# A change to a kernel

A Trainium2 kernel in raw Bass. Each change is traced through the code before it is run; then its result is given, and at the end why.

## The inputs

From the reference program:

~~~python
kernel_name = 'mk_adj_ffn_d1_adj_r2_e8e964'
~~~

The reference program's inputs, by name, type and shape:

~~~text
x: float32 [32, 256, 128]
adj: float32 [32, 256, 256]
nodemask: float32 [32, 256]
L0_gnn_W: float32 [128, 128]
L0_gnn_b: float32 [128]
L0_gnn_a1: float32 [128]
L0_gnn_a2: float32 [128]
L0_gnn_att_b: float32 []
L0_ffn_gate_w: float32 [128, 16]
L0_ffn_gate_b: float32 [16]
L0_ffn_w1: float32 [16, 128, 256]
L0_ffn_b1: float32 [16, 256]
L0_ffn_w2: float32 [16, 256, 128]
L0_ffn_b2: float32 [16, 128]
L0_ffn_gamma: float32 [128]
L0_ffn_beta: float32 [128]
~~~

## The kernel

This version passes the check below. Parts that the changes do not touch are left out, as marked.

~~~python
from contextlib import ExitStack
import concourse.bass as bass
from concourse import mybir
F32 = mybir.dt.float32
BF16 = mybir.dt.bfloat16
I32 = mybir.dt.int32
U32 = mybir.dt.uint32
ALU = mybir.AluOpType
ACT = mybir.ActivationFunctionType
AX = mybir.AxisListType.X
P = 128
D = 128
GRAPHS, NODES = 32, 256
TPG = NODES // P
PAIRS = GRAPHS // 2
RSQRT_BITS = 0x5F3759DF
TPP = 2 * TPG
TILES = GRAPHS * TPG
TOKENS = GRAPHS * NODES
XCHUNKS = ((0, 4), (4, 16), (16, 32), (32, 48), (48, 64))
TPX = max(hi - lo for lo, hi in XCHUNKS)
EXPERTS, HID, TOPK = 16, 256, 2
assert EXPERTS == PAIRS
FC = HID // P
BT = 256
TPB = BT // P
IN_RING = 8
RING = 4
NBLK = -(-(TOKENS * TOPK // BT + EXPERTS) // IN_RING) * IN_RING
BTURNS = NBLK // IN_RING
CAP = TOKENS + BT
PAD_ROW = EXPERTS * CAP
TO, WEIGHT, FIRST = D, D + 1, D + 2
RW = D + 3
B1, B2, W2 = HID, HID + FC, HID + FC + D
WCOLS = W2 + FC * D
HA = D + 2
GT = 4
GROUPS = TILES // GT
CRING = 4
CTURNS = GROUPS // CRING
DVE_FROM = 3
LOOP_FROM, LOOP_TO = 4, PAIRS - 2
SCATTERS = TPP * TOPK
EPS = 1e-5
def begun(turn, ago=1):
    return not isinstance(turn, int) or turn >= ago
def valid(pair):
    return not isinstance(pair, int) or 0 <= pair < PAIRS
def build(nc, x, adj, nodemask, gnn_w, gnn_b, gnn_a1, gnn_a2, att_b, gate_w, gate_b, experts, gamma, beta, out):
    ctx = ExitStack()
    with ctx:
        def sb(name, shape, dt=F32):
            return ctx.enter_context(nc.sbuf_tensor(name, shape, dt))
        def sem(name):
            return ctx.enter_context(nc.semaphore(name))
        sorted_x = nc.dram_tensor("sorted_x", (PAD_ROW + BT, RW), F32, kind="Internal").ap()
        token_y = nc.dram_tensor("token_y", (TOKENS * TOPK, D), F32, kind="Internal").ap()
        ident = sb("ident", [P, P])
        before = sb("before", [P, P], BF16)
        ones = sb("ones", [P, P], BF16)
        ones_f = sb("ones_f", [P, P])
# ... lines 63 to 67 left out
        neg_half = sb("neg_half", [P, TPX])
        eps_t = sb("eps_t", [P, 1])
        w_raw = sb("w_raw", [D, D])
        mask_rows = sb("mask_rows", [TILES, P])
        vec = sb("vec", [P, 4])
        a1_bc = sb("a1_bc", [P, P])
        w_aug = sb("w_aug", [P, HA])
        u1_bc = sb("u1_bc", [P, P])
        h_bias = sb("h_bias", [1, HA])
        att_b_sb = sb("att_b_sb", [1, 1])
        gate_w_sb = sb("gate_w_sb", [D, EXPERTS])
        gate_b_bc = sb("gate_b_bc", [P, EXPERTS])
        gamma_bc = sb("gamma_bc", [P, D])
        beta_bc = sb("beta_bc", [P, D])
        mask_t = sb("mask_t", [P, TILES])
        mask_sq = sb("mask_sq", [P, TILES])
        xmid = sb("xmid", [P, TILES, D])
# ... lines 85 to 91 left out
        xnT = sb("xnT", [P, TPP * P])
# ... lines 93 to 96 left out
        st2 = sb("st2", [P, TPP, 6])
        mv2 = sb("mv2", [P, TPP, 2])
        rs2 = sb("rs2", [P, 2, TPP])
        var_eps = sb("var_eps", [P, 2, TPP])
        bits = sb("bits", [P, 2, TPP], I32)
        newton = sb("newton", [P, 4, TPP])
        lead = sb("lead", [P, TPP])
        xrow = sb("xrow", [P, 2, TOPK, TPP, RW])
        xn2 = sb("xn2", [P, TPP, D])
        xn2T = sb("xn2T", [P, TPP * P])
        logits = sb("logits", [P, TPP, EXPERTS])
        m8 = sb("m8", [P, TPP, 8])
        i8 = sb("i8", [P, TPP, 8], U32)
        onehot = sb("onehot", [P, TPP, TOPK, EXPERTS])
# ... lines 111 to 137 left out
        psum = ctx.enter_context(nc.psum_tensor("psum", [P, 8, 512], F32))
        xT_ps, adjT_ps, h_ps, s1_ps, agg_ps, route_ps = (
            psum[:, 0, :], psum[:, 1:3, :], psum[:, 3, :], psum[:, 4, :], psum[:, 5:7, :], psum[:, 7, :])
        agg_v = agg_ps[:, :, 0:TPG * (D + 1)].rearrange("p g (t c) -> p g t c", c=D + 1)
        h_v = h_ps[:, 0:TPG * HA].rearrange("p (t c) -> p t c", c=HA)
        gate_v = route_ps[:, 0:TPP * EXPERTS].rearrange("p (t e) -> p t e", e=EXPERTS)
        rank_v = route_ps[:, TPP * EXPERTS:2 * TPP * EXPERTS].rearrange("p (t e) -> p t e", e=EXPERTS)
        total_v = route_ps[:, 2 * TPP * EXPERTS:(2 * TPP + 1) * EXPERTS]
        weights_in, consts_in, late_in, w2_in = (
            sem("weights_in"), sem("consts_in"), sem("late_in"), sem("w2_in"))
        const_done = sem("const_done")
        pool_step, dve_step = sem("pool_step"), sem("dve_step")
        setup_pe, setup_dve = sem("setup_pe"), sem("setup_dve")
        x_in = [sem(f"x_in{c}") for c in range(len(XCHUNKS))]
        adj_in_s = [sem(f"adj_in{p}") for p in range(2)]
        stats1, rstd1_done, xn_done = sem("stats1"), sem("rstd1_done"), sem("xn_done")
        xT_done, xT_copied = sem("xT_done"), sem("xT_copied")
# ... lines 155 to 159 left out
        x2T_done, x2T_copied, gate_done = sem("x2T_done"), sem("x2T_copied"), sem("gate_done")
# ... lines 161 to 175 left out
        def free_after(i, slot):
            return 16 * SCATTERS * ((i - slot) // 2)
        x_v = x.rearrange("g (t p) c -> p (g t) c", p=P)
        out_v = out.rearrange("g (t p) c -> p (g t) c", p=P)
        adj_v = adj.rearrange("g (t p) n -> g p t n", p=P)
        token_v = token_y.rearrange("(t p k) c -> p t k c", p=P, k=TOPK)
        block = ctx.enter_context(nc.Block())
        @block.sync
        def _(sp):
            for dst, src in ((w_raw[:, :], gnn_w), (vec[:, 0:1], gnn_a1.rearrange("(p a) -> p a", a=1)),
                             (vec[:, 1:2], gnn_a2.rearrange("(p a) -> p a", a=1)),
                             (vec[:, 2:3], gnn_b.rearrange("(p a) -> p a", a=1)),
                             (h_bias[:, 0:D], gnn_b.rearrange("(a c) -> a c", a=1)),
                             (att_b_sb[:, :], att_b.rearrange("(a c) -> a c", a=1))):
                sp.dma_start(dst, src).then_inc(weights_in, 16)
            sp.dma_start(mask_rows[:, :], nodemask.rearrange("g (t p) -> (g t) p", p=P)).then_inc(consts_in, 16)
            def load_adj(i):
                for p in range(2):
                    if begun(i):
                        sp.wait_ge(adjT_g, 2 * i + p - 1)
                    sp.dma_start(adj_in[:, p, :, :], adj_v[2 * i + p, :, :, :]).then_inc(adj_in_s[p], 16)
            def load_w2(e):
                sp.dma_start(w2[:, bass.ds(e, 1), :], experts[bass.ds(e, 1), :, W2:WCOLS].rearrange("a p c -> p a c")
                             ).then_inc(w2_in, 16)
            load_adj(0)
            for dst, src in ((gate_w_sb[:, :], gate_w), (gate_b_bc[:, :], gate_b.partition_broadcast(P)),
                             (gamma_bc[:, :], gamma.partition_broadcast(P)),
                             (beta_bc[:, :], beta.partition_broadcast(P))):
                sp.dma_start(dst, src).then_inc(late_in, 16)
            load_w2(0)
            with sp.Fori(1, PAIRS) as i:
                load_adj(i)
                load_w2(i)
            sp.dma_start(sorted_x[PAD_ROW:PAD_ROW + BT, :].rearrange("(p t) c -> p t c", t=TPB),
                         pad_rows[:, :, :]).then_inc(filled, 16)
            sp.wait_ge(fill_done, 1)
            for e in range(0, EXPERTS, 2):
                row = sp.value_load(fill_row[0:1, e:e + 1], min_val=0, max_val=PAD_ROW - BT)
                sp.dma_start(sorted_x[bass.ds(row, BT), :].rearrange("(p t) c -> p t c", t=TPB),
                             pad_rows[:, :, :]).then_inc(filled, 16)
            sp.wait_ge(table_done, 1)
            def load_block(k, q):
                b = k * IN_RING + q
# ... lines 219 to 237 left out
            for q in range(RING):
                sp.wait_ge(yb_out[q], 16 * TPB * NBLK // RING)
            def load_group(k, q):
                g = k * CRING + q
                if begun(k):
                    sp.wait_ge(added, g - CRING + 1)
                sp.dma_start(got[:, q, :, :, :], token_v[:, bass.ds(g * GT, GT), :, :]).then_inc(got_in[q], 16)
            for q in range(CRING):
                load_group(0, q)
# ... lines 247 to 249 left out
            for q in range(CRING):
                sp.wait_ge(res_out[q], 16 * CTURNS)
        @block.gpsimd
        def _(pool):
            g = nc.gpsimd
            g.memset(ident[:, :], 0.0).then_inc(pool_step, 1)
            g.memset(before[:, :], 1.0).then_inc(pool_step, 1)
            g.memset(pad_rows[:, :, :], 0.0).then_inc(pool_step, 1)
            g.memset(ones[:, :], 1.0).then_inc(const_done, 1)
            g.memset(ones_f[:, :], 1.0).then_inc(const_done, 1)
            g.memset(neg_half[:, :], -0.5).then_inc(const_done, 1)
            g.memset(eps_t[:, :], EPS).then_inc(const_done, 1)
            for k in range(TOPK):
                g.memset(xrow[:, :, k, :, FIRST], 1.0 - k).then_inc(const_done, 1)
            pool.wait_ge(pool_step, 3)
            g.affine_select(out=ident[:, :], in_=ident[:, :], compare_op=ALU.not_equal, fill=1.0, base=0,
                            pattern=[[-1, P]], channel_multiplier=1).then_inc(const_done, 1)
            g.affine_select(out=before[:, :], in_=before[:, :], compare_op=ALU.is_gt, fill=0.0, base=0,
                            pattern=[[1, P]], channel_multiplier=-1).then_inc(const_done, 1)
            for dst, pattern, base, by_partition in (
                    (iota_e[:, :], [[1, EXPERTS]], 0, 0), (iota_p[:, :], [[0, 1]], 0, 1),
                    (first_row[:, :], [[CAP, EXPERTS]], 0, 0), (result_row[:, :, :], [[1, TOPK], [2 * P, TILES]], 0, 2),
                    (pad_rows[:, :, TO], [[2, TPB]], 2 * TOKENS, 2 * TPB)):
                g.iota(dst, pattern=pattern, base=base, channel_multiplier=by_partition,
                       allow_small_or_imprecise_dtypes=True).then_inc(const_done, 1)
            def rstd1_of(c):
                lo, hi = XCHUNKS[c]
                pool.wait_ge(stats1, c + 1)
                g.tensor_scalar(rs1[:, lo:hi], mv1[:, lo:hi, 1], EPS, None, ALU.add).then_inc(pool_step, 1)
                g.tensor_scalar(shift1[:, 0, lo:hi], mv1[:, lo:hi, 0], -1.0, None, ALU.mult).then_inc(pool_step, 1)
                pool.wait_ge(pool_step, 3 + 3 * c + 2)
# ... lines 281 to 284 left out
            def scatter(slot):
                for t in range(TPP):
                    for k in range(TOPK):
                        pool.indirect_dma_start(
                            sorted_x, bass.IndirectOffsetOnAxis(ap=rows[:, slot, t, k:k + 1], axis=0),
                            xrow[:, slot, k, t, :], None).then_inc(scattered[slot], 16)
            def turn(i, slot):
                pool.wait_ge(xrow_done, i + 1)
                pool.wait_ge(rows_done, i + 1)
                pool.sem_inc(pool_passed, 1)
                scatter(slot)
# ... lines 296 to 308 left out
            def finish(k, q):
                i = k * CRING + q
                pool.wait_ge(z_done, i + 1)
                g.tensor_tensor(z[:, q, :, :], z[:, q, :, :], gamma_bc[:, None, :].broadcast_to([P, GT, D]), ALU.mult
                                ).then_inc(scaled, 1)
                if begun(k):
                    pool.wait_ge(res_out[q], 16 * k)
                pool.wait_ge(scaled, i + 1)
                g.tensor_tensor(res[:, q, 0:DVE_FROM, :], z[:, q, 0:DVE_FROM, :], xmid[:, bass.ds(i * GT, DVE_FROM), :],
                                ALU.add).then_inc(res_done, 1)
            for q in range(CRING):
                finish(0, q)
            with pool.Fori(1, CTURNS) as k:
                for q in range(CRING):
                    finish(k, q)
        @block.scalar
        def _(act):
            def load_x(c):
                lo, hi = XCHUNKS[c]
                act.dma_start(xmid[:, lo:hi, :], x_v[:, lo:hi, :]).then_inc(x_in[c], 16)
            load_x(0)
            act.wait_ge(weights_in, 16 * 6)
            load_x(1)
            def norm1(i):
                act.wait_ge(rstd1_done, i + 1)
                if begun(i):
                    act.wait_ge(xT_done, i)
                for t in range(TPP):
                    tile = bass.ds(i * TPP + t, 1)
                    last = act.activation(xn[:, t, :], xmid[:, tile, :].rearrange("p a c -> p (a c)"), ACT.Identity,
                                          bias=shift1[:, 1, tile], scale=rstd1[:, tile])
                last.then_inc(xn_done, 1)
            def transposed2(i):
                act.wait_ge(x2T_done, i + 1)
                if begun(i):
                    act.wait_ge(gate_done, i)
                act.copy(xn2T[:, :], xT_ps).then_inc(x2T_copied, 1)
            def keep(i, slot):
                if begun(i, 2):
                    act.wait_ge(scattered[slot], free_after(i, slot))
                act.copy(xrow[:, slot, :, :, TO], result_row[:, :, bass.ds(i * TPP, TPP)])
                act.copy(xrow[:, slot, :, :, 0:D], xn2[:, None, :, :].broadcast_to([P, TOPK, TPP, D])).then_inc(x_kept, 1)
            def weigh(i, slot):
                act.wait_ge(chosen_done, i + 1)
                for k in range(TOPK):
                    last = act.activation(xrow[:, slot, k, :, WEIGHT], lead[:, :], ACT.Sigmoid, scale=1.0 - 2.0 * k)
                last.then_inc(xrow_done, 1)
            def transposed(i):
                act.wait_ge(xT_done, i + 1)
                if begun(i):
                    act.wait_ge(h_g, 2 * i)
                act.copy(xnT[:, :], xT_ps).then_inc(xT_copied, 1)
            def keep_h(i, p, slot):
                act.wait_ge(h_g, 2 * i + p + 1)
                if begun(i, 2):
                    act.wait_ge(agg_g, 2 * i + p - 3)
                act.copy(h_sb[:, slot, p, :, :], h_v).then_inc(h_sb_g, 1)
            def sigmoids(i, slot):
                act.wait_ge(s1_done, i + 1)
# ... lines 368 to 375 left out
            def norm2(i):
                act.wait_ge(rstd2_done, i + 1)
                if begun(i):
                    act.wait_ge(x2T_done, i)
                    act.wait_ge(x_kept, i)
                for t in range(TPP):
                    last = act.activation(xn2[:, t, :], xmid[:, bass.ds(i * TPP + t, 1), :].rearrange("p a c -> p (a c)"),
                                          ACT.Identity, bias=rs2[:, 1, t:t + 1], scale=rs2[:, 0, t:t + 1])
                last.then_inc(xn2_done, 1)
            def turn(m, slot):
                if valid(m + 1):
                    keep_h(m + 1, 0, 1 - slot)
                if valid(m - 2):
                    transposed2(m - 2)
                if valid(m + 2):
                    norm1(m + 2)
                if valid(m + 1):
                    keep_h(m + 1, 1, 1 - slot)
                    sigmoids(m + 1, 1 - slot)
                if valid(m + 2):
                    transposed(m + 2)
                if valid(m - 2):
                    keep(m - 2, slot)
                if valid(m - 1):
                    norm2(m - 1)
                if valid(m - 2):
                    weigh(m - 2, slot)
            act.wait_ge(const_done, 13)
            norm1(0)
            for c in range(2, len(XCHUNKS)):
                load_x(c)
            transposed(0)
            for m in range(-1, LOOP_FROM):
                turn(m, m % 2)
# ... lines 410 to 439 left out
            def deviation(k, q):
                act.wait_ge(y_done, k * CRING + q + 1)
                act.activation(rs3[:, q, 0, :], mv3[:, q, :, 1], ACT.Sqrt, bias=eps_t[:, :]).then_inc(std_done, 1)
# ... lines 443 to 452 left out
            def store_group(k, q):
                g = k * CRING + q
                act.wait_ge(res_done, g + 1)
                act.wait_ge(dve_added, g + 1)
                act.dma_start(out_v[:, bass.ds(g * GT, GT), :], res[:, q, :, :]).then_inc(res_out[q], 16)
# ... lines 458 to 472 left out
        def _(dve):
            v = nc.vector
            steps = [0]
            def step(instruction):
                instruction.then_inc(dve_step, 1)
                steps[0] = steps[0] + 1
                return steps[0]
            def setup():
                dve.wait_ge(weights_in, 16 * 6)
                v.tensor_copy(a1_bc[:, :], vec[:, 0:1].broadcast_to([P, P])).then_inc(setup_dve, 1)
                v.tensor_tensor(vec[:, 3:4], vec[:, 0:1], vec[:, 1:2], ALU.add).then_inc(setup_dve, 1)
                v.memset(h_bias[:, D:D + 1], 1.0).then_inc(setup_dve, 1)
                v.memset(w_aug[:, D:D + 1], 0.0).then_inc(setup_dve, 1)
                dve.wait_ge(const_done, 13)
                step(v.tensor_copy(count[:, :], first_row[:, :]))
                dve.wait_ge(setup_pe, 1)
                n = step(v.tensor_copy(mask_t[:, :], psum[:, 1, 0:TILES]))
                v.tensor_copy(w_aug[:, 0:D], psum[:, 0, 0:P]).then_inc(setup_dve, 1)
                v.tensor_copy(w_aug[:, D + 1:D + 2], psum[:, 0, P:P + 1]).then_inc(setup_dve, 1)
                v.tensor_copy(u1_bc[:, :], psum[:, 0, 2 * P:3 * P]).then_inc(setup_dve, 1)
                v.tensor_tensor(h_bias[:, D + 1:D + 2], psum[0:1, 0, P + 1:P + 2], att_b_sb[:, :], ALU.add
                                ).then_inc(setup_dve, 1)
                dve.wait_ge(dve_step, n)
                step(v.tensor_tensor(mask_sq[:, :], mask_t[:, :], mask_t[:, :], ALU.mult))
            def stats_of(c):
                lo, hi = XCHUNKS[c]
                dve.wait_ge(x_in[c], 16)
                if c:
                    dve.wait_ge(stats1, c)
                for t in range(lo, hi):
                    n = step(v.bn_stats(st1[:, t - lo, :], xmid[:, t, :]))
                dve.wait_ge(dve_step, n)
                for t in range(lo, hi):
                    last = v.bn_aggr(mv1[:, t, :], st1[:, t - lo, :])
                last.then_inc(stats1, 1)
            def attend(i, p, t):
                if t == 0:
                    dve.wait_ge(adjT_g, 2 * i + p + 1)
                    dve.wait_ge(sig_g, 2 * i + p + 1)
                last = v.scalar_tensor_tensor(
                    out=att[:, p, t, :], in0=adjT_ps[:, p, t * NODES:(t + 1) * NODES],
                    scalar=mask_t[:, bass.ds((2 * i + p) * TPG + t, 1)], in1=sig[:, p, t, :], op0=ALU.mult, op1=ALU.mult)
                if t == TPG - 1:
                    last.then_inc(att_g, 1)
            def by_graph(cols, i):
                return cols[:, bass.ds(i * TPP, TPP)].rearrange("p (g t) -> p g t", t=TPG)
            def row_numbers(i):
                dve.wait_ge(rank_done, i + 1)
                return step(v.tensor_tensor(row_of[:, :, :], rank_v, count[:, None, :].broadcast_to([P, TPP, EXPERTS]),
                                            ALU.add))
            def pick(n):
                dve.wait_ge(dve_step, n)
                v.tensor_tensor(count[:, :], count[:, :], total_v, ALU.add).then_inc(ranks_used, 1)
                return step(v.tensor_tensor(picked[:, :, :, :], onehot[:, :, :, :],
                                            row_of[:, :, None, :].broadcast_to([P, TPP, TOPK, EXPERTS]), ALU.mult))
            def place(i, slot, n):
                if begun(i, 2):
                    dve.wait_ge(scattered[slot], free_after(i, slot))
                dve.wait_ge(dve_step, n)
                with nc.allow_low_precision(reason="whole numbers below 2**24 are summed in float32, then stored as int32"):
                    v.tensor_reduce(rows[:, slot, :, :], picked[:, :, :, :], axis=AX, op=ALU.add).then_inc(rows_done, 1)
            def residual_and_place(m, slot):
                i, res, put, now = m - 1, valid(m - 1), valid(m - 3), valid(m)
                if res:
                    dve.wait_ge(agg_g, 2 * i + 2)
                    n = step(v.tensor_tensor(den[:, 0, :, :], agg_v[:, :, :, D], by_graph(mask_t, i), ALU.mult))
                if res:
                    dve.wait_ge(dve_step, n)
                    n = step(v.tensor_scalar(den[:, 1, :, :], den[:, 0, :, :], 1e-8, None, ALU.add))
                if res:
                    dve.wait_ge(dve_step, n)
                    n = step(v.reciprocal(den[:, 2, :, :], den[:, 1, :, :]))
                if now:
                    attend(m, 0, 0)
                if res:
                    dve.wait_ge(dve_step, n)
                    n = step(v.tensor_tensor(den[:, 3, :, :], den[:, 2, :, :], by_graph(mask_sq, i), ALU.mult))
                if put:
                    r = row_numbers(m - 3)
                if res:
                    dve.wait_ge(dve_step, n)
                    for t in range(TPP):
                        row = xmid[:, bass.ds(i * TPP + t, 1), :].rearrange("p a c -> p (a c)")
                        ins = v.scalar_tensor_tensor(out=row, in0=agg_v[:, t // TPG, t % TPG, 0:D],
                                                     scalar=den[:, 3, t // TPG, t % TPG:t % TPG + 1],
                                                     in1=row, op0=ALU.mult, op1=ALU.add)
                    ins.then_inc(xmid_done, 1)
                if put:
                    r = pick(r)
                if now:
                    attend(m, 0, 1)
                if put:
                    place(m - 3, slot, r)
            def variance_and_attention(m):
                i, var, now, n = m - 1, valid(m - 1), valid(m), None
                if var:
                    dve.wait_ge(xmid_done, i + 1)
                    dve.sem_inc(dve_passed, 1)
                    for t in range(TPP):
                        n = step(v.bn_stats(st2[:, t, :], xmid[:, bass.ds(i * TPP + t, 1), :].rearrange("p a c -> p (a c)")))
                if now:
                    attend(m, 1, 0)
                if var:
                    dve.wait_ge(dve_step, n)
                    dve.sem_inc(dve_passed, 1)
                    for t in range(TPP):
                        n = step(v.bn_aggr(mv2[:, t, :], st2[:, t, :]))
                if now:
                    attend(m, 1, 1)
                if var:
                    dve.wait_ge(dve_step, n)
                    n = step(v.tensor_scalar(var_eps[:, 0, :], mv2[:, :, 1], EPS, None, ALU.add))
                    step(v.tensor_scalar(var_eps[:, 1, :], mv2[:, :, 1], EPS, -0.5, ALU.add, ALU.mult))
                return n
            def half_bits(n):
                dve.wait_ge(dve_step, n)
                return step(v.tensor_scalar(bits[:, 0, :], var_eps[:, 0, :].bitcast(I32), 1, None, ALU.arith_shift_right))
            def first_guess(n):
                dve.wait_ge(dve_step, n)
                return step(v.tensor_scalar(bits[:, 1, :], bits[:, 0, :], -1.0, float(RSQRT_BITS), ALU.mult, ALU.add))
            guesses = [bits[:, 1, :].bitcast(F32), newton[:, 2, :], newton[:, 3, :], rs2[:, 0, :]]
            def square(k, n):
                dve.wait_ge(dve_step, n)
                return step(v.tensor_tensor(newton[:, 0, :], guesses[k], guesses[k], ALU.mult))
            def times_variance(n):
                dve.wait_ge(dve_step, n)
                return step(v.tensor_tensor(newton[:, 1, :], newton[:, 0, :], var_eps[:, 1, :], ALU.mult))
            def better_guess(k, n):
                dve.wait_ge(dve_step, n)
                return step(v.scalar_tensor_tensor(out=guesses[k + 1], in0=newton[:, 1, :], scalar=1.5, in1=guesses[k],
                                                   op0=ALU.add, op1=ALU.mult))
            def shift2(n):
                dve.wait_ge(dve_step, n)
                v.scalar_tensor_tensor(out=rs2[:, 1, :], in0=mv2[:, :, 0], scalar=-1.0, in1=rs2[:, 0, :],
                                       op0=ALU.mult, op1=ALU.mult).then_inc(rstd2_done, 1)
            def gate_logits(i):
                dve.wait_ge(gate_done, i + 1)
                n = step(v.tensor_tensor(logits[:, :, :], gate_v, gate_b_bc[:, None, :].broadcast_to([P, TPP, EXPERTS]),
                                         ALU.add))
                return n
            def largest(n):
                dve.wait_ge(dve_step, n)
                dve.sem_inc(dve_passed, 1)
                for t in range(TPP):
                    n = step(v.max(m8[:, t, :], logits[:, t, :]))
                return n
            def which(i, n):
                dve.wait_ge(dve_step, n)
                dve.sem_inc(dve_passed, 1)
                for t in range(TPP):
                    n = step(v.max_index(i8[:, t, :], m8[:, t, :], logits[:, t, :]))
                if begun(i):
                    dve.wait_ge(xrow_done, i)
                v.tensor_tensor(lead[:, :], m8[:, :, 0], m8[:, :, 1], ALU.subtract)
                return n
            def one_hot(n):
                dve.wait_ge(dve_step, n)
                return step(v.tensor_tensor(
                    onehot[:, :, :, :],
                    i8[:, :, 0:TOPK].rearrange("p t (k a) -> p t k a", a=1).broadcast_to([P, TPP, TOPK, EXPERTS]),
                    iota_e[:, None, None, :].broadcast_to([P, TPP, TOPK, EXPERTS]), ALU.is_equal))
            def choose(n):
                dve.wait_ge(dve_step, n)
                v.tensor_tensor(chosen[:, :, :], onehot[:, :, 0, :], onehot[:, :, 1, :], ALU.add).then_inc(chosen_done, 1)
            def norm_and_route(m, r):
                var, now = valid(m - 1), valid(m - 2)
                if var:
                    r = half_bits(r)
                if now:
                    n = gate_logits(m - 2)
                if var:
                    r = first_guess(r)
                if now:
                    n = largest(n)
                if var:
                    r = square(0, r)
                if now:
                    n = which(m - 2, n)
                if var:
                    r = times_variance(r)
                    r = better_guess(0, r)
                if now:
                    n = one_hot(n)
                if var:
                    r = square(1, r)
                    r = times_variance(r)
                if now:
                    choose(n)
                if var:
                    r = better_guess(1, r)
                    r = square(2, r)
                    r = times_variance(r)
                    r = better_guess(2, r)
                    shift2(r)
            def turn(m, slot):
                residual_and_place(m, 1 - slot)
                norm_and_route(m, variance_and_attention(m))
            stats_of(0)
            setup()
            for c in range(1, len(XCHUNKS) - 1):
                stats_of(c)
            turn(0, 0)
            stats_of(len(XCHUNKS) - 1)
            turn(1, 1)
            turn(2, 0)
            per = steps[0]
            turn(3, 1)
            per = steps[0] - per
            base = steps[0]
# ... lines 682 to 722 left out
            def block_x(k, q):
                b, h = k * IN_RING + q, q % RING
                dve.wait_ge(xbT_ps_done, b + 1)
                if begun(k) or q >= RING:
                    dve.wait_ge(l1_done, b - RING + 1)
                v.tensor_copy(xbT[:, h, :], psum[:, q % 2, 0:BT]).then_inc(xbT_done, 1)
# ... lines 729 to 744 left out
            def add_beta(k):
                tiles = xmid[:, bass.ds(k * GT, GT), :]
                v.tensor_tensor(tiles, tiles, beta_bc[:, None, :].broadcast_to([P, GT, D]), ALU.add)
            base = steps[0]
            def turn_b(k, q):
                block_x(k, q)
                b = k * IN_RING + q - 2
                steps[0] = base + b
                block_y(b, (q - 2) % IN_RING, k * (IN_RING // RING) + (q - 2) // RING)
# ... lines 754 to 768 left out
            def add(k, q):
                dve.wait_ge(got_in[q], 16 * (k + 1))
                if begun(k):
                    dve.wait_ge(z_done, k * CRING + q - CRING + 1)
                v.tensor_tensor(y[:, q, :, :], got[:, q, :, 0, :], got[:, q, :, 1, :], ALU.add).then_inc(added, 1)
            def aggregate(q):
                for t in range(GT):
                    last = v.bn_aggr(mv3[:, q, t, :], st3[:, q, t, :])
                last.then_inc(y_done, 1)
            def stats(k, q):
                dve.wait_ge(added, k * CRING + q + 1)
                dve.sem_inc(dve_passed, 1)
                for t in range(GT):
                    step(v.bn_stats(st3[:, q, t, :], y[:, q, t, :]))
# ... lines 783 to 788 left out
            def finish(k, q):
                g = k * CRING + q
                dve.wait_ge(scaled, g + 1)
                if begun(k):
                    dve.wait_ge(res_out[q], 16 * k)
                v.tensor_tensor(res[:, q, DVE_FROM:GT, :], z[:, q, DVE_FROM:GT, :],
                                xmid[:, bass.ds(g * GT + DVE_FROM, GT - DVE_FROM), :], ALU.add).then_inc(dve_added, 1)
# ... lines 796 to 824 left out
        @block.tensor
        def _(pe):
            mm, tr = nc.tensor.matmul, nc.tensor.transpose
            pe.wait_ge(const_done, 13)
            pe.wait_ge(setup_dve, 4)
            tr(psum[:, 0, 0:P], w_raw[:, :], ident[:, :])
            mm(psum[:, 0, P:P + 1], w_raw[:, :], vec[:, 1:2], start=True, stop=True)
            mm(psum[0:1, 0, P + 1:P + 2], vec[:, 2:3], vec[:, 3:4], start=True, stop=True)
            mm(psum[:, 0, 2 * P:3 * P], w_raw[:, :], a1_bc[:, :], start=True, stop=True)
            pe.wait_ge(consts_in, 16)
            tr(psum[:, 1, 0:TILES], mask_rows[:, :], ident[0:TILES, 0:TILES]).then_inc(setup_pe, 1)
            pe.wait_ge(setup_dve, 8)
            def transpose_x(i):
                pe.wait_ge(xn_done, i + 1)
                if begun(i, 4):
                    pe.wait_ge(x2T_copied, i - 3)
                for t in range(TPP):
                    last = tr(xT_ps[:, t * P:(t + 1) * P], xn[:, t, :], ident[:, :])
                last.then_inc(xT_done, 1)
            def transpose_adj(i):
                for p in range(2):
                    pe.wait_ge(adj_in_s[p], 16 * (i + 1))
                    if begun(i):
                        pe.wait_ge(att_g, 2 * i + p - 1)
                    for jt in range(TPG):
                        for it in range(TPG):
                            last = tr(adjT_ps[:, p, jt * NODES + it * P:jt * NODES + (it + 1) * P],
                                      adj_in[:, p, it, jt * P:(jt + 1) * P], ident[:, :])
                    last.then_inc(adjT_g, 1)
            def project(i, p):
                if p == 0:
                    pe.wait_ge(xT_copied, i + 1)
                if begun(i) or p:
                    pe.wait_ge(h_sb_g, 2 * i + p)
                for t in range(TPG):
                    c = (p * TPG + t) * P
                    mm(h_v[:, t, :], xnT[:, c:c + P], w_aug[:, :], start=True, stop=False)
                    last = mm(h_v[:, t, :], ones_f[0:1, :], h_bias[:, :], start=False, stop=True)
                last.then_inc(h_g, 1)
            def project_s1(i):
                if begun(i):
                    pe.wait_ge(sig_g, 2 * i)
                mm(s1_ps, u1_bc[:, :], xnT[:, :], start=True, stop=True).then_inc(s1_done, 1)
            def aggregate(i, slot):
                if begun(i):
                    pe.wait_ge(xmid_done, i)
                for p in range(2):
                    pe.wait_ge(h_sb_g, 2 * i + p + 1)
                    pe.wait_ge(att_g, 2 * i + p + 1)
                    for it in range(TPG):
                        for jt in range(TPG):
                            last = mm(agg_v[:, p, it, :], att[:, p, jt, it * P:(it + 1) * P], h_sb[:, slot, p, jt, 0:D + 1],
                                      start=(jt == 0), stop=(jt == TPG - 1))
                    last.then_inc(agg_g, 1)
            def transpose_x2(i, fronts):
                pe.wait_ge(xn2_done, i + 1)
                pe.wait_ge(xT_copied, fronts)
                for t in range(TPP):
                    last = tr(xT_ps[:, t * P:(t + 1) * P], xn2[:, t, :], ident[:, :])
                last.then_inc(x2T_done, 1)
            def gate(i):
                if not begun(i):
                    pe.wait_ge(late_in, 16 * 4)
                pe.wait_ge(x2T_copied, i + 1)
                if begun(i):
                    pe.wait_ge(ranks_used, i)
                for t in range(TPP):
                    last = mm(gate_v[:, t, :], xn2T[:, t * P:(t + 1) * P], gate_w_sb[:, :], start=True, stop=True)
                last.then_inc(gate_done, 1)
            def rank(i):
                pe.wait_ge(chosen_done, i + 1)
                for t in range(TPP):
                    for s in range(t):
                        mm(rank_v[:, t, :], ones[:, :], chosen[:, s, :], start=(s == 0), stop=False)
                    mm(rank_v[:, t, :], before[:, :], chosen[:, t, :], start=(t == 0), stop=True)
                for t in range(TPP):
                    last = mm(total_v, ones[:, :], chosen[:, t, :], start=(t == 0), stop=(t == TPP - 1))
                last.then_inc(rank_done, 1)
            def turn(m, slot):
                if valid(m + 1):
                    project(m + 1, 0)
                if valid(m):
                    transpose_adj(m)
                if valid(m - 3):
                    rank(m - 3)
                if valid(m - 2):
                    transpose_x2(m - 2, m + 2 if not isinstance(m, int) else min(m + 2, PAIRS))
                if valid(m + 1):
                    project_s1(m + 1)
                    project(m + 1, 1)
                if valid(m - 2):
                    gate(m - 2)
                if valid(m + 2):
                    transpose_x(m + 2)
                if valid(m):
                    aggregate(m, slot)
            transpose_x(0)
            for m in range(-1, LOOP_FROM):
                turn(m, m % 2)
            with pe.Fori(0, (LOOP_TO - LOOP_FROM) // 2) as j:
                for s in range(2):
# ... lines 926 to 928 left out
            pe.wait_ge(table_cols, 1)
            mm(psum[0:1, 0, 0:P], blk[:, 7:8], ident[:, :], start=True, stop=True).then_inc(table_ps, 1)
            pe.wait_ge(table_done, 1)
            def turn_x(k, q, early):
# ... lines 933 to 955 left out
            def expert_of(b):
                entry = pe.value_load(tab[0:1, bass.ds(b, 1)], min_val=0, max_val=PAD_ROW * EXPERTS + EXPERTS - 1)
                return bass.ds((entry & (EXPERTS - 1)).with_bounds(min_val=0, max_val=EXPERTS - 1), 1)
# ... lines 959 to 975 left out
def kernel(x, adj, nodemask, L0_gnn_W, L0_gnn_b, L0_gnn_a1, L0_gnn_a2, L0_gnn_att_b, L0_ffn_gate_w, L0_ffn_gate_b,
# ... lines 977 to 994 left out
    args = [nc.dram_tensor(name, a.shape, F32, kind="ExternalInput").ap() for name, a in arrays.items()]
    out = nc.dram_tensor("out_dram", (GRAPHS, NODES, D), F32, kind="ExternalOutput").ap()
# ... lines 997 to 999 left out
~~~

## The check

Each version is built for the chip and then run in the instruction-level simulator with its race detector on. The run must end, and the outputs must be finite and agree with the reference within bounds. A version can fail by a data race, a semaphore race, a deadlock, NaN or inf, wrong values, a read of memory that it has not written, or a refusal by the build. The simulator fills memory that was never written with NaN and refuses most reads of bytes that still belong to an earlier tile.

## Change 1, to the kernel above

~~~diff
--- before.py
+++ after.py
@@ -14,10 +14,12 @@
 TPG = NODES // P
 PAIRS = GRAPHS // 2
 RSQRT_BITS = 0x5F3759DF
+GUESS_BITS = RSQRT_BITS - (1 << 30) - (1 << 22)
 TPP = 2 * TPG
 TILES = GRAPHS * TPG
 TOKENS = GRAPHS * NODES
-XCHUNKS = ((0, 4), (4, 16), (16, 32), (32, 48), (48, 64))
+XCHUNKS = ((0, 4), (4, 8)) + tuple((lo, lo + 8) for lo in range(8, TILES, 8))
+EARLY_X = 3
 TPX = max(hi - lo for lo, hi in XCHUNKS)
 EXPERTS, HID, TOPK = 16, 256, 2
 assert EXPERTS == PAIRS
@@ -56,7 +58,8 @@
             return ctx.enter_context(nc.semaphore(name))
         sorted_x = nc.dram_tensor("sorted_x", (PAD_ROW + BT, RW), F32, kind="Internal").ap()
         token_y = nc.dram_tensor("token_y", (TOKENS * TOPK, D), F32, kind="Internal").ap()
-        ident = sb("ident", [P, P])
+        ident_aug = sb("ident_aug", [P, HA])
+        ident = ident_aug[:, 0:P]
         before = sb("before", [P, P], BF16)
         ones = sb("ones", [P, P], BF16)
         ones_f = sb("ones_f", [P, P])
@@ -68,6 +71,9 @@
         neg_half = sb("neg_half", [P, TPX])
         eps_t = sb("eps_t", [P, 1])
         w_raw = sb("w_raw", [D, D])
+        w_less = sb("w_less", [D, D])
+        e_last = sb("e_last", [1, P])
+        warm = sb("warm", [P, 1])
         mask_rows = sb("mask_rows", [TILES, P])
         vec = sb("vec", [P, 4])
         a1_bc = sb("a1_bc", [P, P])
@@ -77,6 +83,8 @@
         att_b_sb = sb("att_b_sb", [1, 1])
         gate_w_sb = sb("gate_w_sb", [D, EXPERTS])
         gate_b_bc = sb("gate_b_bc", [P, EXPERTS])
+        gate_last = sb("gate_last", [P, EXPERTS])
+        gate_aug = sb("gate_aug", [P, 2, EXPERTS])
         gamma_bc = sb("gamma_bc", [P, D])
         beta_bc = sb("beta_bc", [P, D])
         mask_t = sb("mask_t", [P, TILES])
@@ -97,14 +105,13 @@
         st2 = sb("st2", [P, TPP, 6])
         mv2 = sb("mv2", [P, TPP, 2])
         rs2 = sb("rs2", [P, 2, TPP])
-        var_eps = sb("var_eps", [P, 2, TPP])
+        var_eps = sb("var_eps", [P, TPP])
         bits = sb("bits", [P, 2, TPP], I32)
         newton = sb("newton", [P, 4, TPP])
         lead = sb("lead", [P, TPP])
         xrow = sb("xrow", [P, 2, TOPK, TPP, RW])
         xn2 = sb("xn2", [P, TPP, D])
         xn2T = sb("xn2T", [P, TPP * P])
-        logits = sb("logits", [P, TPP, EXPERTS])
         m8 = sb("m8", [P, TPP, 8])
         i8 = sb("i8", [P, TPP, 8], U32)
         onehot = sb("onehot", [P, TPP, TOPK, EXPERTS])
@@ -145,7 +152,7 @@
         total_v = route_ps[:, 2 * TPP * EXPERTS:(2 * TPP + 1) * EXPERTS]
         weights_in, consts_in, late_in, w2_in = (
             sem("weights_in"), sem("consts_in"), sem("late_in"), sem("w2_in"))
-        const_done = sem("const_done")
+        const_done, gate_ready = sem("const_done"), sem("gate_ready")
         pool_step, dve_step = sem("pool_step"), sem("dve_step")
         setup_pe, setup_dve = sem("setup_pe"), sem("setup_dve")
         x_in = [sem(f"x_in{c}") for c in range(len(XCHUNKS))]
@@ -180,6 +187,9 @@
         adj_v = adj.rearrange("g (t p) n -> g p t n", p=P)
         token_v = token_y.rearrange("(t p k) c -> p t k c", p=P, k=TOPK)
         block = ctx.enter_context(nc.Block())
+        def load_x(engine, c):
+            lo, hi = XCHUNKS[c]
+            engine.dma_start(xmid[:, lo:hi, :], x_v[:, lo:hi, :]).then_inc(x_in[c], 16)
         @block.sync
         def _(sp):
             for dst, src in ((w_raw[:, :], gnn_w), (vec[:, 0:1], gnn_a1.rearrange("(p a) -> p a", a=1)),
@@ -198,10 +208,13 @@
                 sp.dma_start(w2[:, bass.ds(e, 1), :], experts[bass.ds(e, 1), :, W2:WCOLS].rearrange("a p c -> p a c")
                              ).then_inc(w2_in, 16)
             load_adj(0)
-            for dst, src in ((gate_w_sb[:, :], gate_w), (gate_b_bc[:, :], gate_b.partition_broadcast(P)),
+            for dst, src in ((gate_w_sb[:, :], gate_w), (gate_last[:, :], gate_w[D - 1, :].partition_broadcast(P)),
+                             (gate_b_bc[:, :], gate_b.partition_broadcast(P)),
                              (gamma_bc[:, :], gamma.partition_broadcast(P)),
                              (beta_bc[:, :], beta.partition_broadcast(P))):
                 sp.dma_start(dst, src).then_inc(late_in, 16)
+            for c in range(EARLY_X, len(XCHUNKS)):
+                load_x(sp, c)
             load_w2(0)
             with sp.Fori(1, PAIRS) as i:
                 load_adj(i)
@@ -252,13 +265,15 @@
         @block.gpsimd
         def _(pool):
             g = nc.gpsimd
-            g.memset(ident[:, :], 0.0).then_inc(pool_step, 1)
+            g.memset(ident_aug[:, :], 0.0).then_inc(pool_step, 1)
             g.memset(before[:, :], 1.0).then_inc(pool_step, 1)
             g.memset(pad_rows[:, :, :], 0.0).then_inc(pool_step, 1)
             g.memset(ones[:, :], 1.0).then_inc(const_done, 1)
             g.memset(ones_f[:, :], 1.0).then_inc(const_done, 1)
             g.memset(neg_half[:, :], -0.5).then_inc(const_done, 1)
             g.memset(eps_t[:, :], EPS).then_inc(const_done, 1)
+            g.memset(xnT[:, :], 1.0).then_inc(const_done, 1)
+            g.memset(xn2T[:, :], 1.0).then_inc(const_done, 1)
             for k in range(TOPK):
                 g.memset(xrow[:, :, k, :, FIRST], 1.0 - k).then_inc(const_done, 1)
             pool.wait_ge(pool_step, 3)
@@ -323,12 +338,8 @@
                     finish(k, q)
         @block.scalar
         def _(act):
-            def load_x(c):
-                lo, hi = XCHUNKS[c]
-                act.dma_start(xmid[:, lo:hi, :], x_v[:, lo:hi, :]).then_inc(x_in[c], 16)
-            load_x(0)
-            act.wait_ge(weights_in, 16 * 6)
-            load_x(1)
+            for c in range(EARLY_X):
+                load_x(act, c)
             def norm1(i):
                 act.wait_ge(rstd1_done, i + 1)
                 if begun(i):
@@ -342,7 +353,7 @@
                 act.wait_ge(x2T_done, i + 1)
                 if begun(i):
                     act.wait_ge(gate_done, i)
-                act.copy(xn2T[:, :], xT_ps).then_inc(x2T_copied, 1)
+                act.copy(xn2T[0:D - 1, :], xT_ps[0:D - 1, :]).then_inc(x2T_copied, 1)
             def keep(i, slot):
                 if begun(i, 2):
                     act.wait_ge(scattered[slot], free_after(i, slot))
@@ -357,7 +368,7 @@
                 act.wait_ge(xT_done, i + 1)
                 if begun(i):
                     act.wait_ge(h_g, 2 * i)
-                act.copy(xnT[:, :], xT_ps).then_inc(xT_copied, 1)
+                act.copy(xnT[0:D - 1, :], xT_ps[0:D - 1, :]).then_inc(xT_copied, 1)
             def keep_h(i, p, slot):
                 act.wait_ge(h_g, 2 * i + p + 1)
                 if begun(i, 2):
@@ -400,10 +411,9 @@
                     norm2(m - 1)
                 if valid(m - 2):
                     weigh(m - 2, slot)
-            act.wait_ge(const_done, 13)
+            act.wait_ge(const_done, 15)
+            act.activation(warm[:, :], eps_t[:, :], ACT.Sigmoid)
             norm1(0)
-            for c in range(2, len(XCHUNKS)):
-                load_x(c)
             transposed(0)
             for m in range(-1, LOOP_FROM):
                 turn(m, m % 2)
@@ -477,23 +487,34 @@
                 instruction.then_inc(dve_step, 1)
                 steps[0] = steps[0] + 1
                 return steps[0]
-            def setup():
+            def setup_weights():
                 dve.wait_ge(weights_in, 16 * 6)
                 v.tensor_copy(a1_bc[:, :], vec[:, 0:1].broadcast_to([P, P])).then_inc(setup_dve, 1)
                 v.tensor_tensor(vec[:, 3:4], vec[:, 0:1], vec[:, 1:2], ALU.add).then_inc(setup_dve, 1)
+                v.tensor_scalar(w_less[:, :], w_raw[:, :], w_raw[:, D - 1:D], None, ALU.subtract).then_inc(setup_dve, 1)
                 v.memset(h_bias[:, D:D + 1], 1.0).then_inc(setup_dve, 1)
-                v.memset(w_aug[:, D:D + 1], 0.0).then_inc(setup_dve, 1)
-                dve.wait_ge(const_done, 13)
+                v.memset(e_last[:, 0:P - 1], 0.0).then_inc(setup_dve, 1)
+                v.memset(e_last[:, P - 1:P], 1.0).then_inc(setup_dve, 1)
+                dve.wait_ge(const_done, 15)
+                v.tensor_copy(ident_aug[:, D + 1:D + 2], vec[:, 1:2]).then_inc(setup_dve, 1)
                 step(v.tensor_copy(count[:, :], first_row[:, :]))
+            def setup_projection():
                 dve.wait_ge(setup_pe, 1)
+                v.tensor_tensor(h_bias[:, D + 1:D + 2], psum[0:1, 1, 2 * P:2 * P + 1], att_b_sb[:, :], ALU.add
+                                ).then_inc(setup_dve, 1)
+                dve.wait_ge(setup_pe, 2)
                 n = step(v.tensor_copy(mask_t[:, :], psum[:, 1, 0:TILES]))
-                v.tensor_copy(w_aug[:, 0:D], psum[:, 0, 0:P]).then_inc(setup_dve, 1)
-                v.tensor_copy(w_aug[:, D + 1:D + 2], psum[:, 0, P:P + 1]).then_inc(setup_dve, 1)
-                v.tensor_copy(u1_bc[:, :], psum[:, 0, 2 * P:3 * P]).then_inc(setup_dve, 1)
-                v.tensor_tensor(h_bias[:, D + 1:D + 2], psum[0:1, 0, P + 1:P + 2], att_b_sb[:, :], ALU.add
-                                ).then_inc(setup_dve, 1)
+                v.tensor_copy(u1_bc[:, :], psum[:, 2, 0:P]).then_inc(setup_dve, 1)
+                dve.wait_ge(setup_pe, 3)
+                v.tensor_copy(w_aug[:, :], psum[:, 0, 0:HA]).then_inc(setup_dve, 1)
                 dve.wait_ge(dve_step, n)
                 step(v.tensor_tensor(mask_sq[:, :], mask_t[:, :], mask_t[:, :], ALU.mult))
+            def setup_gate():
+                dve.wait_ge(late_in, 16 * 5)
+                n = step(v.tensor_tensor(gate_aug[:, 0, :], gate_w_sb[:, :], gate_last[:, :], ALU.subtract))
+                dve.wait_ge(dve_step, n)
+                v.scalar_tensor_tensor(out=gate_aug[:, 1, :], in0=gate_b_bc[:, :], scalar=ident[:, D - 1:D],
+                                       in1=gate_aug[:, 0, :], op0=ALU.mult, op1=ALU.add).then_inc(gate_ready, 1)
             def stats_of(c):
                 lo, hi = XCHUNKS[c]
                 dve.wait_ge(x_in[c], 16)
@@ -581,22 +602,21 @@
                     attend(m, 1, 1)
                 if var:
                     dve.wait_ge(dve_step, n)
-                    n = step(v.tensor_scalar(var_eps[:, 0, :], mv2[:, :, 1], EPS, None, ALU.add))
-                    step(v.tensor_scalar(var_eps[:, 1, :], mv2[:, :, 1], EPS, -0.5, ALU.add, ALU.mult))
+                    n = step(v.tensor_scalar(var_eps[:, :], mv2[:, :, 1], EPS, -0.5, ALU.add, ALU.mult))
                 return n
             def half_bits(n):
                 dve.wait_ge(dve_step, n)
-                return step(v.tensor_scalar(bits[:, 0, :], var_eps[:, 0, :].bitcast(I32), 1, None, ALU.arith_shift_right))
+                return step(v.tensor_scalar(bits[:, 0, :], var_eps[:, :].bitcast(I32), 1, None, ALU.arith_shift_right))
             def first_guess(n):
                 dve.wait_ge(dve_step, n)
-                return step(v.tensor_scalar(bits[:, 1, :], bits[:, 0, :], -1.0, float(RSQRT_BITS), ALU.mult, ALU.add))
+                return step(v.tensor_scalar(bits[:, 1, :], bits[:, 0, :], -1.0, float(GUESS_BITS), ALU.mult, ALU.add))
             guesses = [bits[:, 1, :].bitcast(F32), newton[:, 2, :], newton[:, 3, :], rs2[:, 0, :]]
             def square(k, n):
                 dve.wait_ge(dve_step, n)
                 return step(v.tensor_tensor(newton[:, 0, :], guesses[k], guesses[k], ALU.mult))
             def times_variance(n):
                 dve.wait_ge(dve_step, n)
-                return step(v.tensor_tensor(newton[:, 1, :], newton[:, 0, :], var_eps[:, 1, :], ALU.mult))
+                return step(v.tensor_tensor(newton[:, 1, :], newton[:, 0, :], var_eps[:, :], ALU.mult))
             def better_guess(k, n):
                 dve.wait_ge(dve_step, n)
                 return step(v.scalar_tensor_tensor(out=guesses[k + 1], in0=newton[:, 1, :], scalar=1.5, in1=guesses[k],
@@ -605,22 +625,17 @@
                 dve.wait_ge(dve_step, n)
                 v.scalar_tensor_tensor(out=rs2[:, 1, :], in0=mv2[:, :, 0], scalar=-1.0, in1=rs2[:, 0, :],
                                        op0=ALU.mult, op1=ALU.mult).then_inc(rstd2_done, 1)
-            def gate_logits(i):
+            def largest(i):
                 dve.wait_ge(gate_done, i + 1)
-                n = step(v.tensor_tensor(logits[:, :, :], gate_v, gate_b_bc[:, None, :].broadcast_to([P, TPP, EXPERTS]),
-                                         ALU.add))
-                return n
-            def largest(n):
-                dve.wait_ge(dve_step, n)
                 dve.sem_inc(dve_passed, 1)
                 for t in range(TPP):
-                    n = step(v.max(m8[:, t, :], logits[:, t, :]))
+                    n = step(v.max(m8[:, t, :], gate_v[:, t, :]))
                 return n
             def which(i, n):
                 dve.wait_ge(dve_step, n)
                 dve.sem_inc(dve_passed, 1)
                 for t in range(TPP):
-                    n = step(v.max_index(i8[:, t, :], m8[:, t, :], logits[:, t, :]))
+                    n = step(v.max_index(i8[:, t, :], m8[:, t, :], gate_v[:, t, :]))
                 if begun(i):
                     dve.wait_ge(xrow_done, i)
                 v.tensor_tensor(lead[:, :], m8[:, :, 0], m8[:, :, 1], ALU.subtract)
@@ -638,12 +653,10 @@
                 var, now = valid(m - 1), valid(m - 2)
                 if var:
                     r = half_bits(r)
-                if now:
-                    n = gate_logits(m - 2)
                 if var:
                     r = first_guess(r)
                 if now:
-                    n = largest(n)
+                    n = largest(m - 2)
                 if var:
                     r = square(0, r)
                 if now:
@@ -668,13 +681,20 @@
                 residual_and_place(m, 1 - slot)
                 norm_and_route(m, variance_and_attention(m))
             stats_of(0)
-            setup()
-            for c in range(1, len(XCHUNKS) - 1):
+            setup_weights()
+            stats_of(1)
+            setup_projection()
+            for c in (2, 3):
                 stats_of(c)
+            setup_gate()
+            stats_of(4)
             turn(0, 0)
-            stats_of(len(XCHUNKS) - 1)
+            for c in (5, 6):
+                stats_of(c)
             turn(1, 1)
+            stats_of(7)
             turn(2, 0)
+            stats_of(8)
             per = steps[0]
             turn(3, 1)
             per = steps[0] - per
@@ -825,15 +845,16 @@
         @block.tensor
         def _(pe):
             mm, tr = nc.tensor.matmul, nc.tensor.transpose
-            pe.wait_ge(const_done, 13)
-            pe.wait_ge(setup_dve, 4)
-            tr(psum[:, 0, 0:P], w_raw[:, :], ident[:, :])
-            mm(psum[:, 0, P:P + 1], w_raw[:, :], vec[:, 1:2], start=True, stop=True)
-            mm(psum[0:1, 0, P + 1:P + 2], vec[:, 2:3], vec[:, 3:4], start=True, stop=True)
-            mm(psum[:, 0, 2 * P:3 * P], w_raw[:, :], a1_bc[:, :], start=True, stop=True)
+            pe.wait_ge(const_done, 15)
+            pe.wait_ge(setup_dve, 7)
+            mm(psum[0:1, 1, 2 * P:2 * P + 1], vec[:, 2:3], vec[:, 3:4], start=True, stop=True).then_inc(setup_pe, 1)
+            mm(psum[:, 2, 0:P], w_less[:, :], a1_bc[:, :], start=True, stop=True)
             pe.wait_ge(consts_in, 16)
             tr(psum[:, 1, 0:TILES], mask_rows[:, :], ident[0:TILES, 0:TILES]).then_inc(setup_pe, 1)
+            mm(psum[:, 0, 0:HA], w_less[:, :], ident_aug[:, :], start=True, stop=False)
             pe.wait_ge(setup_dve, 8)
+            mm(psum[:, 0, 0:HA], e_last[:, :], h_bias[:, :], start=False, stop=True).then_inc(setup_pe, 1)
+            pe.wait_ge(setup_dve, 10)
             def transpose_x(i):
                 pe.wait_ge(xn_done, i + 1)
                 if begun(i, 4):
@@ -858,8 +879,7 @@
                     pe.wait_ge(h_sb_g, 2 * i + p)
                 for t in range(TPG):
                     c = (p * TPG + t) * P
-                    mm(h_v[:, t, :], xnT[:, c:c + P], w_aug[:, :], start=True, stop=False)
-                    last = mm(h_v[:, t, :], ones_f[0:1, :], h_bias[:, :], start=False, stop=True)
+                    last = mm(h_v[:, t, :], xnT[:, c:c + P], w_aug[:, :], start=True, stop=True)
                 last.then_inc(h_g, 1)
             def project_s1(i):
                 if begun(i):
@@ -884,12 +904,12 @@
                 last.then_inc(x2T_done, 1)
             def gate(i):
                 if not begun(i):
-                    pe.wait_ge(late_in, 16 * 4)
+                    pe.wait_ge(gate_ready, 1)
                 pe.wait_ge(x2T_copied, i + 1)
                 if begun(i):
                     pe.wait_ge(ranks_used, i)
                 for t in range(TPP):
-                    last = mm(gate_v[:, t, :], xn2T[:, t * P:(t + 1) * P], gate_w_sb[:, :], start=True, stop=True)
+                    last = mm(gate_v[:, t, :], xn2T[:, t * P:(t + 1) * P], gate_aug[:, 1, :], start=True, stop=True)
                 last.then_inc(gate_done, 1)
             def rank(i):
                 pe.wait_ge(chosen_done, i + 1)
@@ -903,7 +923,7 @@
             def turn(m, slot):
                 if valid(m + 1):
                     project(m + 1, 0)
-                if valid(m):
+                if valid(m) and begun(m):
                     transpose_adj(m)
                 if valid(m - 3):
                     rank(m - 3)
@@ -919,6 +939,7 @@
                 if valid(m):
                     aggregate(m, slot)
             transpose_x(0)
+            transpose_adj(0)
             for m in range(-1, LOOP_FROM):
                 turn(m, m % 2)
             with pe.Fori(0, (LOOP_TO - LOOP_FROM) // 2) as j:
~~~

### Trace

1. The hunks in order.
- `GUESS_BITS` is new; `XCHUNKS` becomes 9 chunks, (0,4), (4,8), (8,16) to (56,64); `TPX` is 8.
- `ident` becomes columns 0:128 of `ident_aug` [128,130].
- New buffers: `w_less`, `e_last`, `warm`, `gate_last`, `gate_aug`; `var_eps` loses a plane; `logits` goes; `gate_ready` is new.
- SP: five `late_in` loads, then x chunks 3 to 8.
- Pool: memsets of `ident_aug`, `xnT`, `xn2T`.
- ACT: chunks 0 to 2 load at once; the copies into `xnT` and `xn2T` cover partitions 0:127; the `const_done` wait is 15; a Sigmoid writes `warm`.
- DVE: setup splits in three and reads PSUM banks 0, 1, 2; the rsqrt guess starts from the negative half variance; `max` and `max_index` read `gate_v` in bank 7; `stats_of` is spread among the turns.
- PE: setup matmuls into banks 1, 2, 1, 0, 0; biases fold into `w_aug` and `gate_aug`; `transpose_adj(0)` moves before the loop.

2. Counts. `const_done`: 4 memsets, 2 new, 2 for `FIRST`, 2 `affine_select`, 5 `iota` make 15. `late_in`: 5 DMAs, wait 80. `setup_dve`: `a1_bc` 1, `vec` 2, `w_less` 3, `h_bias[D]` 4, `e_last` 5 and 6, `ident_aug[D+1]` 7, `h_bias[D+1]` 8, `u1_bc` 9, `w_aug` 10. PE waits at 7, 8 and 10, each on everything issued so far that it needs. `setup_pe` goes 1, 2, 3. All counts agree.

3. Bank 1 in setup. The first matmul writes `psum[0:1, 1, 256:257]` and increments `setup_pe` to 1. PE then issues the bank 2 matmul, `pe.wait_ge(consts_in, 16)`, and `tr(psum[:, 1, 0:TILES], ...)`, which writes partitions 0 to 127 of bank 1. DVE, after `dve.wait_ge(setup_pe, 1)`, reads `psum[0:1, 1, 2 * P:2 * P + 1]`, bank 1, quadrant 0. Are the DVE read and the transpose ordered?
- DVE after PE: the read waits only for value 1. The transpose supplies value 2, and `dve.wait_ge(setup_pe, 2)` stands after the read.
- PE after DVE: the read supplies `setup_dve` 8. The last PE wait on `setup_dve` before the transpose is `setup_dve >= 7`; `pe.wait_ge(setup_dve, 8)` stands after it.
- Indirectly: `consts_in` comes from an SP DMA issued before any SP wait, so it carries nothing from DVE.

The columns are disjoint (256 against 0:64). The Trainium skill, page "PSUM — Partial Sum Buffer", states that two engines on one bank and quadrant collide even at different addresses, and that the guard must be by bank and quadrant. In the passing code one `setup_pe` increment followed every setup write and every DVE read came after it. Now a TensorE write and a VectorE read of bank 1, quadrant 0, have no order in either direction: a PSUM bank conflict.

4. How close in time? `stats_of(1)` stands between `setup_weights()` and `setup_projection()`: 4 `bn_stats`, a wait, 4 `bn_aggr`. On many schedules PE finishes the transpose during those. That separation is timing only; no semaphore carries it, and a late `mask_rows` load would close the gap.

5. The other setup banks. Bank 2 is read at `setup_pe >= 2`; the same skill page states that matmuls complete in program order, and a PE transpose is a matmul, so value 2 covers the bank 2 write. Bank 0 is read at value 3, after both matmuls. The mask read of bank 1 and the `u1_bc` read of bank 2 precede `setup_dve` 10 in the DVE queue, and PE passes that wait before `transpose_x(0)` (bank 0) and `transpose_adj(0)` (banks 1, 2). The mask copy increments `dve_step`, not `setup_dve`, as in the old code, and two DVE instructions follow it before value 10. The bank 0 group has one `start=True` and no other start in that bank between its two matmuls.

6. The algebra. A normalised row sums to zero, so feature 127 equals minus the sum of the rest. `w_less[o, d] = W[o, d] - W[o, 127]`; against `ident_aug` this gives `w_aug[d, o]` with row 127 zero, column 128 zero, column 129 `w_less.T @ a2`. `e_last.T @ h_bias` fills row 127 with the bias, 1.0 and the attention constant. Row 127 of `xnT` holds the 1.0 of the memset, since the copy stops at 127 partitions. `u1_bc` row 127 is zero. `gate_aug[:, 1]` is `gate_w[d] - gate_w[127]`, plus `gate_b` on partition 127 through `ident[:, 127]`. The products equal the old ones up to rounding.

7. First writes. The `xnT` and `xn2T` memsets are inside the 15 that ACT, DVE and PE all wait on. `ident_aug` column 129 is written by DVE after `const_done >= 15`, which follows the `affine_select` behind `pool_step >= 3`. `warm` reads `eps_t` after the same wait. Every new name has its writer ahead of its reader.

8. The guess. Let b be the bits of v. The bits of -v/2 as a signed integer are b - 2^23 - 2^31; the arithmetic shift gives b/2 - 2^22 - 2^30. Negated and added to `GUESS_BITS`: -b/2 + 2^22 + 2^30 + R - 2^30 - 2^22 = R - b/2, the old guess. The removed `step` lowers `per`, which is measured from `steps[0]`.

9. Bank 7. DVE reads `gate_v` for pair i after `gate_done >= i + 1`. `rank(i)` waits on `chosen_done >= i + 1`, which follows `one_hot` and its wait on the `max_index` steps. `gate(i + 1)` waits on `ranks_used >= i + 1`, later still. `max` has one PSUM input; `max_index` has `m8` in SBUF and one PSUM input, which VectorE may read. This closes.

10. Chunks and `rstd1_done`. `norm1(i)` waits for `rstd1_done >= i + 1` per pair. Chunks 0 and 1 now hold one pair each, later chunks two. The increment is in the left-out part of `rstd1_of`, so its amount is not traced. If statistics gate by chunk: `aggregate(0)` needs no more than `norm1(2)` from ACT turn 0 territory, chunk 2; DVE `turn(3)` needs pairs up to 4, chunk 3; all nine `stats_of` calls precede `turn(3, 1)`, each ahead of the residual write to its tiles (turn m writes tiles 4(m-1) to 4m-1). The SP x loads precede any SP wait on `adjT_g`. No cycle shows.

11. `transpose_adj`. Pair 0 runs once before the loop; `begun(0)` is false in turn 0, and turns 1 onward run it, so `adjT_g` counts 2, 4, up to 32 as before. `valid(-1)` is false.

12. Weighing. Counts, algebra, first writes and bank 7 close. The one printed fault is in step 3: the DVE read of `psum[0:1, 1, 256:257]` and the mask transpose into bank 1 lack an order on every schedule, although they overlap in time only on some. It lies in setup, before any loop. The remaining doubt is whether the conflict is flagged when the columns are disjoint and the accesses fall apart in time; in that case the version would pass. The forecast is a data race by PSUM bank conflict on bank 1.

Verdict before the run: it fails with a data race (chance of passing: 27 in 100).

### Result

The version failed with a data race.

~~~text
PsumBankConflict: PSUM bank conflict (core 0): DVE READ(psum) and the earlier PE WRITE(psum) both use PSUM bank 1, partitions 0-31, and nothing orders them: the earlier instruction is PE instruction #3 and engine DVE is only synchronized with PE instructions through #1.
Prior Instruction I-3785 :  PE Matmult wait:S[consts_in]>=16 out=[dt.float32@psum_set+512:[[4096, 128], [1, 64]]] in=[dt.float32@ident_aug_set:[[130, 64], [1, 64]], dt.float32@mask_rows_set:[[128, 64], [1, 128]]] start_tensor_calc=True stop_tensor_calc=True is_transpose=True tile_size=(64, 128) tile_position=(0, 0)  update:S[setup_pe]++1
Current Instruction I-2050 : DVE TensorTensor wait:S[setup_pe]>=1 out=[dt.float32@h_bias_set+129:[[130, 1], [1, 1]]] in=[dt.float32@psum_set+768:[[4096, 1], [1, 1]], dt.float32@att_b_sb_set:[[1, 1], [1, 1]]] op=AluOpType.add  update:S[setup_dve]++1
~~~

## Trying a fix

Step 3 found it: I-3785 is the mask transpose behind `consts_in` and I-2050 the `h_bias` read waiting for `setup_pe` 1, both in bank 1, partitions 0-31. A repair must separate banks or order them; bank 3, otherwise unused in setup, needs no new wait.

~~~diff
--- before.py
+++ after.py
@@ -501,5 +501,5 @@
             def setup_projection():
                 dve.wait_ge(setup_pe, 1)
-                v.tensor_tensor(h_bias[:, D + 1:D + 2], psum[0:1, 1, 2 * P:2 * P + 1], att_b_sb[:, :], ALU.add
+                v.tensor_tensor(h_bias[:, D + 1:D + 2], psum[0:1, 3, 2 * P:2 * P + 1], att_b_sb[:, :], ALU.add
                                 ).then_inc(setup_dve, 1)
                 dve.wait_ge(setup_pe, 2)
@@ -848,5 +848,5 @@
             pe.wait_ge(const_done, 15)
             pe.wait_ge(setup_dve, 7)
-            mm(psum[0:1, 1, 2 * P:2 * P + 1], vec[:, 2:3], vec[:, 3:4], start=True, stop=True).then_inc(setup_pe, 1)
+            mm(psum[0:1, 3, 2 * P:2 * P + 1], vec[:, 2:3], vec[:, 3:4], start=True, stop=True).then_inc(setup_pe, 1)
             mm(psum[:, 2, 0:P], w_less[:, :], a1_bc[:, :], start=True, stop=True)
             pe.wait_ge(consts_in, 16)
~~~

The read stays behind `setup_pe` 1, now in a bank that no other setup instruction uses. The next write to bank 3 is `project(0, 0)`, after PE passes `setup_dve` 8 and 10. Bank 1 then holds only the mask, read at `setup_pe` 2. No count or space changes. The remaining risk is a later fault that the early stop hid, likely around left-out `rstd1_of` lines and the new chunks. Chance of passing: 83 in 100.

The patched version passed the check.

The patched version passes. This confirms that moving the scalar's write and read to bank 3 removes the conflict; the two hunks were run only together, and not on a chip. It is a cure, not a quieted check: the early read keeps its wait at `setup_pe` 1, no wait is added, and nothing of the change is given up. The later fault that the forecast suspected near left-out `rstd1_of` lines was a guess and did not show.

## Why change 1 failed

The deciding rule is the Trainium skill's, page "PSUM — Partial Sum Buffer": two engines on one bank and quadrant need an order even at disjoint columns. In the kernel before the change, the single `setup_pe` increment sat on the mask transpose, the last setup write, and every setup read of PSUM followed it. A chip is exposed too: by that page an overlap raises `PSUM_COLLISION` and the reader can get wrong data. Whether the two overlap depends on timing, such as when `mask_rows` lands.

The trace in hindsight. Step 3 decided it and holds. The result settles the doubt of step 12: the conflict is reported although the columns are disjoint, because it turns on the missing order. Step 10 rested on the left-out increment of `rstd1_done` and said so; the patched version passes the simulator with that code unchanged.

To carry over. When one PE completion increment is split into several so that another engine can read PSUM earlier, check each early read against every later PE write to the same bank and quadrant, whatever the columns, up to the next wait that orders them. The same check applies to any two of TensorE, VectorE and ScalarE, reads and writes alike.
